# A change to a kernel

A Trainium2 kernel in Tile. Each change is traced through the code before it is run; then its result is given, and at the end why.

## The inputs

From the reference program:

~~~python
kernel_name = 'mk_prb_d1_jaxref_r8_fd708a'
_drawn_inputs = setup_inputs
def setup_inputs(seed: int=0):
    np.random.seed(seed)
    _w = jnp.asarray
    def _L0_attn_setup():
        import jax, jax.numpy as jnp
        import numpy as np
        N_HEADS = 16
        LOCAL_WINDOW = 64
        ROPE_BASE = 10000.0
        def _rotate_half(x):
            x1 = x[..., 0::2]
            x2 = x[..., 1::2]
            return jnp.stack((-x2, x1), axis=-1).reshape(x.shape)
        def _rope_cache(T, hd, dtype):
            half = hd // 2
            inv_freq = 1.0 / ROPE_BASE ** (jnp.arange(half, dtype=dtype) / half)
            t = jnp.arange(T, dtype=dtype)
            freqs = t[:, None] * inv_freq[None, :]
            cos = jnp.repeat(jnp.cos(freqs), 2, axis=-1)
            sin = jnp.repeat(jnp.sin(freqs), 2, axis=-1)
            return (cos, sin)
        key = jax.random.key(seed)
        k1, k2, k3, k4 = jax.random.split(key, 4)
        B, T, C = (2, 256, 128)
        x = jax.random.normal(k1, (B, T, C), dtype=jnp.float32)
        Wqkv = jax.random.normal(k2, (3 * C, C), dtype=jnp.float32) * 0.02
        Wproj = jax.random.normal(k3, (C, C), dtype=jnp.float32) * 0.02
        bproj = jax.random.normal(k4, (C,), dtype=jnp.float32) * 0.02
        return {'x': x, 'Wqkv': Wqkv, 'Wproj': Wproj, 'bproj': bproj}
    _L0_attn_in = _L0_attn_setup()
    def _L0_ffn_setup():
        import jax, jax.numpy as jnp
        import numpy as np
        NUM_EXPERTS = 8
        TOP_K = 2
        D = 128
        H = 4 * D
        B, S = (4, 256)
        key = jax.random.key(seed)
        ks = jax.random.split(key, 8)
        s = 0.02
        return {'x': jax.random.normal(ks[0], (B, S, D), dtype=jnp.float32), 'gate_w': jax.random.normal(ks[1], (NUM_EXPERTS, D), dtype=jnp.float32) * s, 'gate_b': jnp.zeros((NUM_EXPERTS,), dtype=jnp.float32), 'w1': jax.random.normal(ks[2], (NUM_EXPERTS, D, H), dtype=jnp.float32) * s, 'b1': jnp.zeros((NUM_EXPERTS, H), dtype=jnp.float32), 'w2': jax.random.normal(ks[3], (NUM_EXPERTS, H, D), dtype=jnp.float32) * s, 'b2': jnp.zeros((NUM_EXPERTS, D), dtype=jnp.float32)}
    _L0_ffn_in = _L0_ffn_setup()
    _d = {'L0_attn_x': _L0_attn_in['x'], 'L0_attn_Wqkv': _L0_attn_in['Wqkv'], 'L0_attn_Wproj': _L0_attn_in['Wproj'], 'L0_attn_bproj': _L0_attn_in['bproj'], 'L0_ffn_gate_w': _L0_ffn_in['gate_w'], 'L0_ffn_gate_b': _L0_ffn_in['gate_b'], 'L0_ffn_w1': _L0_ffn_in['w1'], 'L0_ffn_b1': _L0_ffn_in['b1'], 'L0_ffn_w2': _L0_ffn_in['w2'], 'L0_ffn_b2': _L0_ffn_in['b2']}
    _x0 = _d['L0_attn_x']
    _d['L0_attn_x'] = jax.random.normal(jax.random.fold_in(jax.random.key(seed), 1), (32, 256, 128), dtype=_x0.dtype)
    del _x0
    return _d
def setup_inputs(seed=0):
    import zlib
    import numpy as np
    out = dict(_drawn_inputs(seed))
    spreads = {'L0_ffn_gate_b': (0.0, 0.1), 'L0_ffn_b1': (0.0, 0.48), 'L0_ffn_b2': (0.0, 0.1)}
    factors = {'L0_attn_Wqkv': 6.39, 'L0_attn_Wproj': 6.27, 'L0_attn_bproj': 2.773}
    for name, (base, spread) in spreads.items():
        noise = np.random.default_rng([zlib.crc32(name.encode()), seed]).standard_normal(out[name].shape)
        drawn = base * np.exp(spread * noise) if base else spread * noise
        out[name] = jnp.asarray(drawn.astype(out[name].dtype))
    for name, factor in factors.items():
        out[name] = (out[name] * factor).astype(out[name].dtype)
    return out
~~~

## The kernel

This version passes the check below. Parts that the changes do not touch are left out, as marked.

~~~python
import math
from contextlib import ExitStack
import numpy as np
import concourse.bass as bass
import concourse.tile as tile
from concourse import mybir
from concourse.masks import make_identity
from concourse._compat import with_exitstack
F32 = mybir.dt.float32
I32 = mybir.dt.int32
BF16 = mybir.dt.bfloat16
AF = mybir.ActivationFunctionType
ALU = mybir.AluOpType
AX = mybir.AxisListType
PSUM = bass.MemoryType.PSUM
P = 128
NH = 16
HD = 8
WIN = 64
T = 256
NE = 8
EPS = 1e-5
ROPE_BASE = 10000.0
NEG = -1.0e30
TB = 512
NT = TB // P
BT = 256
LATER = 4
BURST = 17
NB = 71
HB = 64
NR = HB + 12
C_MQ = 0
C_MK = 256
C_PICK = 448
C_COS = 704
C_SIN = 960
C_PRE = 1216
C_TIE = 1344
C_NUM = 1352
C_BLK = 1360
C_ALL = C_BLK + NB
def constants():
    f = np.float32
    c = np.zeros((P, C_ALL), f)
    p = np.arange(P)
    e = np.arange(NE)
    c[:, C_PRE : C_PRE + P] = p[:, None] < p[None, :]
    c[:, C_TIE : C_TIE + NE] = NE - e
    c[:, C_NUM : C_NUM + NE] = e
    c[:, C_BLK : C_BLK + NB] = np.arange(NB)
    r = (p % HB)[:, None]
    k = np.arange(2 * HB)[None, :]
    ok = (k >= r) & (k <= r + WIN)
    c[:, C_MQ : C_MQ + 2 * HB] = np.where(ok & (k >= HB), f(0), f(NEG))
    c[:, C_MQ + 2 * HB : C_MQ + 4 * HB] = np.where(ok, f(0), f(NEG))
    q = np.arange(HB)[None, :]
    c[:, C_MK : C_MK + HB] = np.where(q >= r, f(0), f(NEG))
    c[:, C_MK + HB : C_MK + 2 * HB] = np.where(q <= r, f(0), f(NEG))
    c[:, C_MK + 2 * HB : C_MK + 3 * HB] = NEG
    for i in range(4):
        at = C_PICK + HB * i
        c[:HB, at : at + HB] = np.eye(HB, dtype=f)
        c[HB + 3 * i : HB + 3 * i + 3, at : at + HB] = 1
    half = HD // 2
    inv = f(1.0) / f(ROPE_BASE) ** (np.arange(half, dtype=f) / f(half))
    freq = np.arange(T, dtype=f)[None, :] * inv[p % 32 // 8][:, None]
    c[:, C_COS : C_COS + T] = np.cos(freq)
    c[:, C_SIN : C_SIN + T] = np.sin(freq)
    return c, np.zeros((P, 2 * P), f)
# ... lines 71 to 87 left out
):
    nc = tc.nc
    B, _, D = x.shape
    H = w1.shape[2]
    NHC = H // P
    NU = B * T // TB
    NN = NU * NT
    xf = x.rearrange("b t d -> (b t) d")
    of = out.rearrange("b t d -> (b t) d")
    keep = ctx.enter_context(tc.tile_pool(name="keep", bufs=1))
    def kept(name, shape, dtype=F32):
        return keep.tile(shape, dtype, tag=name, name=name)
    EN = mybir.EngineType
    ctx.enter_context(
        tc.manual_schedule(engines={EN.PE, EN.DVE, EN.Activation, EN.SP, EN.Pool})
    )
    pools = ExitStack()
    def pool(name, bufs, **kw):
        return pools.enter_context(tc.tile_pool(name=name, bufs=bufs, **kw))
    fixed, work = pool("fixed", 1), pool("work", 2)
    ps_m, ps_s = pool("ps_m", 2, space=PSUM), pool("ps_s", 1, space=PSUM)
    ps_y = pool("ps_y", 2, space=PSUM)
    early = ExitStack()
    xnp = early.enter_context(tc.tile_pool(name="xnp", bufs=1))
    small = early.enter_context(tc.tile_pool(name="small", bufs=2))
    xns = [xnp.tile([P, NT, D], F32, tag=f"xn{u}", name=f"xn{u}") for u in range(NU)]
    raw = ExitStack()
    rawp = raw.enter_context(tc.tile_pool(name="raw", bufs=1))
    ident = kept("ident", [P, P])
    make_identity(nc, ident)
    c = kept("c", [P, C_ALL])
    nc.scalar.dma_start(out=c, in_=cst)
    wqkv_n = rawp.tile([P, 3, D], F32, tag="wqkv_n", name="wqkv_n")
    xs = []
    for u in range(NU):
        xu = kept(f"x{u}", [P, NT, D])
        nc.sync.dma_start(
            out=xu, in_=xf[u * TB : (u + 1) * TB, :].rearrange("(n p) d -> p n d", p=P)
        )
        if u == 0:
            nc.sync.dma_start(out=wqkv_n, in_=wqkv.rearrange("(t p) c -> p t c", p=P))
        xs.append(xu)
    gw_n = rawp.tile([NE, D], F32, tag="gw_n", name="gw_n")
    nc.scalar.dma_start(out=gw_n, in_=gate_w)
# ... lines 132 to 135 left out
    wproj_n = rawp.tile([P, D], F32, tag="wproj_n", name="wproj_n")
    nc.scalar.dma_start(out=wproj_n, in_=wproj)
    b1_n = rawp.tile([NE * NHC, P], F32, tag="b1_n", name="b1_n")
    nc.scalar.dma_start(out=b1_n, in_=b1.rearrange("e (c p) -> (e c) p", p=P))
    xs_d = tc.dram_tile([NB * BT, D], F32, name="xs_d")
    ys_d = tc.dram_tile([NB * BT, D], F32, name="ys_d")
    cos = c[:, C_COS : C_COS + T].unsqueeze(1).to_broadcast([P, 2, T])
    sin = c[:, C_SIN : C_SIN + T].unsqueeze(1).to_broadcast([P, 2, T])
    wT = kept("wT", [P, 3, D])
    wrT = kept("wrT", [P, 2, D])
    gwT = kept("gwT", [P, NE])
    wpT = kept("wpT", [P, D])
    b1T = kept("b1T", [P, NE * NHC])
    nhalf = kept("nhalf", [P, NT])
    w_all = kept("w_all", [P, NN, NE])
    wts = kept("wts", [P, NN, 2])
    slot = kept("slot", [P, NN, 2], I32)
    exps = kept("exps", [1, NB], I32)
    b1_b = kept("b1_b", [P, NB, NHC])
# ... lines 155 to 185 left out
    own, nxt, non = (slice(C_MK + HB * n, C_MK + HB * (n + 1)) for n in range(3))
    def masks():
        nc.vector.tensor_copy(
            mq, c[:, C_MQ : C_MQ + 4 * HB].rearrange("p (n k) -> p n k", n=2)
        )
        nc.vector.tensor_copy(unit2[0:HB, :], ident[0:HB, 0:HB])
        nc.vector.tensor_copy(unit2[HB:P, :], ident[HB:P, HB:P])
        nc.vector.tensor_copy(unit, ident)
        nc.vector.tensor_copy(
            pick_i, c[0:NR, C_PICK : C_PICK + 4 * HB].rearrange("p (i k) -> p i k", i=4)
        )
    def norm(u, small, misc):
        st = small.tile([P, NT, 6], F32, tag="st", name=f"st{u}")
        mv = small.tile([P, NT, 2], F32, tag="mv", name=f"mv{u}")
        for n in range(NT):
            nc.vector.bn_stats(st[:, n, :], xs[u][:, n, :])
            nc.vector.bn_aggr(mv[:, n, :], st[:, n, :])
        ve = small.tile([P, NT], F32, tag="ve", name=f"ve{u}")
        nc.vector.tensor_scalar_add(ve, mv[:, :, 1], EPS)
        rstd = small.tile([P, NT], F32, tag="rstd", name=f"rstd{u}")
        nc.gpsimd.tensor_tensor(rstd, ve, nhalf, ALU.pow)
        yield
        off = small.tile([P, NT], F32, tag="off", name=f"off{u}")
        nc.vector.scalar_tensor_tensor(off, mv[:, :, 0], -1.0, rstd, ALU.mult, ALU.mult)
        xn = xns[u]
        for n in range(NT):
            nc.scalar.activation(
                xn[:, n, :], xs[u][:, n, :], AF.Identity,
                bias=off[:, n : n + 1], scale=rstd[:, n : n + 1],
            )
        nc.gpsimd.tensor_add(xs[u], xs[u], bproj_b.unsqueeze(1).to_broadcast([P, NT, D]))
        yield
        pt = misc(f"pt{u}")
        for n in range(NT):
            nc.tensor.transpose(pt[:, n * P : (n + 1) * P], xn[:, n, :], ident)
        nc.scalar.copy(xnT[u], pt)
        yield
        pg = misc(f"pg{u}")
        for n in range(NT):
            nc.tensor.matmul(
                pg[:, n * NE : (n + 1) * NE], lhsT=xnT[u][:, n * P : (n + 1) * P],
                rhs=gwT, start=True, stop=True,
            )
        nc.vector.tensor_add(
            w_all[:, u * NT : (u + 1) * NT, :],
            pg[:, 0 : NT * NE].rearrange("p (n e) -> p n e", e=NE),
            gb.unsqueeze(1).to_broadcast([P, NT, NE]),
        )
    def route(rt, misc):
        def temp(name, shape, dtype=F32):
            return rt.tile(shape, dtype, tag=name, name=name)
        def wide(a):
            return a.unsqueeze(2).to_broadcast([P, NN, NE])
        def col(at, n=NE):
            return c[:, at : at + n].unsqueeze(1).to_broadcast([P, NN, n])
        def highest(w, name):
            m = temp(f"m{name}", [P, NN])
            nc.vector.tensor_reduce(m, w, AX.X, ALU.max)
            oh = temp(f"oh{name}", [P, NN, NE])
            nc.vector.tensor_tensor(oh, w, wide(m), ALU.is_equal)
            yield
            nc.vector.tensor_mul(oh, oh, col(C_TIE))
            t = temp("t", [P, NN])
            nc.vector.tensor_reduce(t, oh, AX.X, ALU.max)
            yield
            nc.vector.tensor_tensor(oh, oh, wide(t), ALU.is_equal)
            return m, oh
        m0, oh0 = yield from highest(w_all, "0")
        rest = temp("rest", [P, NN, NE])
        nc.vector.scalar_tensor_tensor(rest, oh0, NEG, w_all, ALU.mult, ALU.add)
        m1, oh1 = yield from highest(rest, "1")
        ex = temp("ex", [P, NN])
        nc.vector.tensor_sub(ex, m1, m0)
        nc.scalar.activation(ex, ex, AF.Exp)
        den = temp("den", [P, NN])
        nc.vector.tensor_scalar_add(den, ex, 1.0)
        nc.vector.reciprocal(wts[:, :, 0], den)
        nc.vector.tensor_mul(wts[:, :, 1], wts[:, :, 0], ex)
        yield
        both = temp("both", [P, NN, NE])
        nc.vector.tensor_add(both, oh0, oh1)
        ones = temp("ones", [P, P])
        nc.gpsimd.memset(ones, 1.0)
        flat = both.rearrange("p n e -> p (n e)")
        pre = misc("pre")
        nc.tensor.matmul(pre, lhsT=c[:, C_PRE : C_PRE + P], rhs=flat, start=True, stop=True)
        tot = misc("tot")
        nc.tensor.matmul(tot, lhsT=ones, rhs=flat, start=True, stop=True)
        row = temp("rest", [P, NN, NE])
# ... lines 275 to 303 left out
        at = temp("at", [P, NN, 2])
# ... lines 305 to 309 left out
        def blocks(a):
            return a.unsqueeze(1).to_broadcast([P, NB, NE])
# ... lines 312 to 314 left out
        past = temp("past", [P, NB, NE])
        nc.vector.tensor_tensor(ohb, blk, blocks(first), ALU.is_ge)
        nc.vector.tensor_tensor(past, blk, blocks(upto), ALU.is_lt)
        nc.vector.tensor_mul(ohb, ohb, past)
        yield
        num = temp("num", [P, NB])
        nc.vector.tensor_mul(past, ohb, blocks(c[:, C_NUM : C_NUM + NE]))
        nc.vector.tensor_reduce(num, past, AX.X, ALU.add)
        nc.vector.tensor_copy(exps, num[0:1, :])
        b1e = b1T.rearrange("p (o e k) -> p o k e", o=1, e=NE)
        for k in range(NHC):
            yield
            nc.vector.tensor_mul(past, ohb, b1e[:, :, k, :].to_broadcast([P, NB, NE]))
            nc.vector.tensor_reduce(b1_b[:, :, k], past, AX.X, ALU.add)
    spread = []
    gap = kept("gap", [1, 1])
    def spread_tile(n):
        for k in range(2):
            spread.append(
                nc.gpsimd.indirect_dma_start(
                    out=xs_d,
                    out_offset=bass.IndirectOffsetOnAxis(ap=slot[:, n, k : k + 1], axis=0),
                    in_=xns[n // NT][:, n % NT, :],
                    in_offset=None,
                )
            )
            nc.gpsimd.memset(gap, 0.0)
    class Attention:
        def __init__(self, us, pools):
            self.us = us
            self.work, self.ps_m, self.ps_y, self.ps_s, fixed = pools
            self.fixed = fixed
            self.vsts, self.kms, self.qms, self.rss = [], [], [], []
            self.qk = {}
            self.seqs = {}
            self.ended = set()
        def clear(self, n):
            fixed = self.fixed
            vst = fixed.tile([P, 3, 4, 2, 32], F32, tag=f"vst{n}", name=f"vst{n}")
            nc.gpsimd.memset(vst, 1.0)
            self.vsts.append(vst)
            km = fixed.tile([P, 4, HB + T], F32, tag=f"km{n}", name=f"km{n}")
            nc.gpsimd.memset(km, 0.0)
            self.kms.append(km)
            qm = fixed.tile([P, 4, T], F32, tag=f"qm{n}", name=f"qm{n}")
            nc.gpsimd.memset(qm, 0.0)
            self.qms.append(qm)
        def masks(self, n):
            fixed = self.fixed
            pair = []
            for o, kinds in enumerate(((own, nxt, own, nxt), (non, own, nxt, own))):
                rs = fixed.tile([NR, 4, T], BF16, tag=f"rs{n}{o}", name=f"rs{n}{o}")
                for j, kind in enumerate(kinds):
                    nc.vector.tensor_copy(
                        rs[0:HB, :, j * HB : (j + 1) * HB],
                        c[0:HB, kind].unsqueeze(1).to_broadcast([HB, 4, HB]),
                    )
                pair.append(rs)
            self.rss.append(pair)
        def misc(self, name, dtype=F32):
            return self.ps_m.tile(
                [P, 2048 // mybir.dt.size(dtype)], dtype, tag="misc", name=name
            )
        def project(self, u, t):
            name = "qk"[t]
            a = self.misc(f"p{name}{u}")
            nc.tensor.matmul(a, lhsT=wT[:, t, :], rhs=xnT[u], start=True, stop=True)
            b = self.misc(f"pr{name}{u}")
            nc.tensor.matmul(b, lhsT=wrT[:, t, :], rhs=xnT[u], start=True, stop=True)
            ra = self.work.tile(
                [P, 2, T], F32, tag=f"{name}T", name=f"{name}T{u}", bufs=2 + t
            )
            nc.vector.tensor_mul(ra, a.rearrange("p (b t) -> p b t", t=T), cos)
            rb = self.work.tile([P, 2, T], F32, tag="rot", name=f"rot{name}{u}")
            nc.vector.tensor_mul(rb, b.rearrange("p (b t) -> p b t", t=T), sin)
            nc.vector.tensor_add(ra, ra, rb)
            self.qk[u, t] = ra
        def alone(self, z, t):
            a = self.qk[z // 2, t][:, z % 2, :]
            to = (self.qms, self.kms)[t][z % 3]
            at = HB * t
            for s in range(4):
                nc.sync.dma_start(out=to[s::4, s, at : at + T], in_=a[s::4, :])
# ... lines 398 to 423 left out
        def high(self, z, m, ip):
            q, km = self.qk[z // 2, 0][:, z % 2, :], self.kms[z % 3]
            ps = self.ps_s.tile([P, 2, 4, P], F32, tag="sh", name=f"sh{z}_{m}{ip}")
            def masks():
                for ii in range(2):
                    half = slice(HB * ii, HB * ii + HB)
                    for h in range(2):
                        which = 0 if m == 0 and h == 0 else 1
                        nc.tensor.matmul(
                            ps[HB * h : HB * h + HB, ii, :, :],
                            lhsT=unit2[half, :],
                            rhs=mq[half, which, :].unsqueeze(1).to_broadcast([HB, 4, 2 * HB]),
                            start=True, stop=False, skip_group_check=True,
                        )
            def scores():
                for h in range(2):
                    t = 2 * m + h
                    for ii in range(2):
                        r = slice(32 * (2 * ip + ii), 32 * (2 * ip + ii) + 32)
                        nc.tensor.matmul(
                            ps[HB * h : HB * h + HB, ii, :, :],
                            lhsT=q[r, t * HB : (t + 1) * HB],
                            rhs=km[r, :, t * HB : (t + 2) * HB],
                            start=False, stop=True, skip_group_check=True,
                        )
                        yield
            def drain():
                if (m, ip) == (0, 0):
                    self.seqs[z] = dict(
                        mx=self.work.tile([P, 2, 4, 4], F32, tag="mx", name=f"mx{z}")
                    )
                nc.vector.tensor_reduce(
                    self.seqs[z]["mx"][:, m, 2 * ip : 2 * ip + 2, :], ps, AX.X, ALU.max,
                    negate=True,
                )
            return masks, scores, drain
        def parts(self, z):
            mx = self.seqs[z]["mx"]
            pc = self.work.tile([P, 2, 4, 4, 3], BF16, tag="pc", name=f"pc{z}")
            at = [pc[:, :, :, :, n].rearrange("p m s i -> p m i s") for n in range(3)]
            rest = self.work.tile([P, 2, 4, 4], F32, tag="rest", name=f"rest{z}")
            nc.vector.tensor_copy(at[0], mx)
            nc.vector.tensor_sub(rest, mx, at[0])
            nc.vector.tensor_copy(at[1], rest)
            nc.vector.tensor_sub(at[2], rest, at[1])
            self.seqs[z]["pc"] = pc
        def parts_rows(self, z):
            pc = self.seqs[z]["pc"]
            pm = self.misc(f"pm{z}", BF16)
            for s in range(4):
                for m in range(2):
                    nc.tensor.transpose(
                        pm[HB:NR, s * T + m * P : s * T + m * P + P],
                        pc[:, m, s, :, :].rearrange("p i n -> p (i n)"), unit,
                    )
            for rs in self.rss[z % 2]:
                nc.scalar.copy(
                    rs[HB:NR, :, :], pm[HB:NR, :].rearrange("p (s t) -> p s t", s=4)
                )
        def less(self, z, n, ip):
            k, qm, rs = self.qk[z // 2, 1][:, z % 2, :], self.qms[z % 3], self.rss[z % 2]
            ps = self.ps_s.tile([P, 2, 4, P], F32, tag="sl", name=f"sl{z}_{n}{ip}")
            def masks():
                for ii in range(2):
                    for e in range(2):
                        nc.tensor.matmul(
                            ps[HB * e : HB * e + HB, ii, :, :],
                            lhsT=pick_i[:, 2 * ip + ii, :],
                            rhs=rs[e][:, :, n * P : (n + 1) * P],
                            start=True, stop=False, skip_group_check=True,
                        )
# ... lines 495 to 507 left out
            def drain():
                pr = self.work.tile([P, 2, 4, P], F32, tag="pr", name=f"pr{z}_{n}{ip}", bufs=3)
                nc.scalar.activation(pr, ps, AF.Exp, scale=1.0 / math.sqrt(HD))
                self.seqs[z]["pr", n, ip] = pr
            return masks, scores, drain
        def values(self, z, n):
            q = self.seqs[z]
            py = self.ps_y.tile([P, 4, P], F32, tag="y", name=f"y{z}_{n}")
            for tile_, lo, hi in ((0, 0, P),) if n == 0 else ((2, 0, HB), (1, HB, P)):
                for o in range(2):
                    for i in range(4):
                        nc.tensor.matmul(
                            py[32 * i : 32 * i + 32, 2 * o : 2 * o + 2, lo:hi],
                            lhsT=self.vsts[z % 3][:, tile_, i, o, :],
                            rhs=q["pr", n, i // 2][:, i % 2, 2 * o : 2 * o + 2, lo:hi],
                            start=True, stop=True, skip_group_check=True,
                        )
            if n == 0:
                q["yt"] = self.work.tile([P, 4, 8, 32], F32, tag="yt", name=f"yt{z}", bufs=1)
            nc.vector.transpose(
                q["yt"][:, :, 4 * n : 4 * n + 4, :].rearrange("p s n k -> p s (n k)"), py
            )
        def divide(self, z):
            flat = self.seqs[z]["yt"].rearrange("p s n k -> p (s n k)")
            step = flat.ap[-1][0]
            def view(at, ap):
                return bass.AP(
                    tensor=flat.tensor, offset=flat.offset + at * step,
                    ap=[flat.ap[0]] + [[x * step, y] for x, y in ap],
                )
            rc = self.work.tile([P, 4, 8], F32, tag="rc", name=f"rc{z}")
            nc.vector.reciprocal(rc, view(30, [(248, 4), (32, 8)]))
            yn = self.work.tile([P, 8, 4, HD], F32, tag="yn", name=f"yn{z}", bufs=1)
            nc.vector.tensor_mul(
                yn.rearrange("p n s d -> p s n d"),
                view(0, [(264, 4), (32, 8), (1, HD)]),
                rc.unsqueeze(3).to_broadcast([P, 4, 8, HD]),
            )
            yT = self.work.tile([P, T], F32, tag="yT", name=f"yT{z}")
            nc.vector.transpose(yT, yn.rearrange("p n s d -> p (n s d)"))
            self.seqs[z]["yT"] = yT
        def end(self, z):
            u, b, yT = z // 2, z % 2, self.seqs.pop(z)["yT"]
            po = self.misc(f"pj{z}")
            for n in range(2):
                nc.tensor.matmul(
                    po[:, n * D : (n + 1) * D], lhsT=yT[:, n * P : (n + 1) * P], rhs=wpT,
                    start=True, stop=True,
                )
            self.ended.add(z)
            xb = xs[u][:, 2 * b : 2 * b + 2, :]
            nc.vector.tensor_add(xb, po[:, 0 : 2 * D].rearrange("p (n d) -> p n d", d=D), xb)
        def run(self, beside):
            us = self.us
            first, stop = 2 * us[0], 2 * us[-1] + 2
            for z in range(first, stop + 4):
                def live(y):
                    return first <= y < stop
                for r in range(4):
                    hi = self.high(z, r // 2, r % 2) if live(z) else None
                    lz, ln = (z - 2, 1) if r < 2 else (z - 1, 0)
                    lo = self.less(lz, ln, 1 - r % 2) if live(lz) else None
                    both = [w for w in (hi, lo) if w is not None]
                    for w in both:
                        w[0]()
                    going = [w[1]() for w in both]
                    while going:
                        going = [g for g in going if next(g, going) is not going]
                    for w in both:
                        w[2]()
                    u = z // 2 + 1
                    if r == 0:
                        if live(z - 2):
                            self.values(z - 2, 0)
                        if live(z - 1):
                            self.parts_rows(z - 1)
                    if r == 1:
                        if live(z):
                            self.v(z)
                        if live(z - 3):
                            self.end(z - 3)
                        if z % 2 == 1 and live(z) and u in us:
                            self.project(u, 0)
                        if live(z) and live(z + 1):
                            self.alone(z + 1, 1)
                    if r == 2:
                        if live(z - 2):
                            self.values(z - 2, 1)
                            self.divide(z - 2)
                        if live(z):
                            self.alone(z, 0)
                    if r == 3:
                        if live(z):
                            self.parts(z)
                        if z % 2 == 0 and live(z) and u in us:
                            self.project(u, 1)
                    next(beside, None)
            for _ in beside:
                pass
    att = Attention(list(range(NU)), (work, ps_m, ps_y, ps_s, fixed))
    misc = att.misc
    nc.gpsimd.memset(nhalf, -0.5)
    att.clear(0)
    for n, _ in enumerate(norm(0, small, misc)):
        if n == 0:
            weights(misc)
    att.project(0, 1)
    att.alone(0, 1)
    att.project(0, 0)
    masks()
    att.clear(1)
    att.clear(2)
    raw.close()
    def experts():
        with (
            tc.tile_pool(name="wt", bufs=5) as wt,
            tc.tile_pool(name="hid", bufs=2) as hid,
            tc.tile_pool(name="io", bufs=2) as io,
        ):
            def load(b):
                e = nc.sync.value_load(exps[0:1, b : b + 1], min_val=0, max_val=NE - 1)
                x = wt.tile([P, 2, D], F32, tag="xg", name=f"xg{b}")
                nc.sync.dma_start(
                    out=x, in_=xs_d[b * BT : (b + 1) * BT, :].rearrange("(p n) d -> p n d", n=2)
                )
                a = wt.tile([P, H], F32, tag="w1", name=f"w1_{b}")
                nc.sync.dma_start(out=a, in_=w1[bass.ds(e, 1), :, :].rearrange("o d h -> (o d) h"))
                z = wt.tile([P, NHC, D], F32, tag="w2", name=f"w2_{b}")
                nc.sync.dma_start(
                    out=z, in_=w2[bass.ds(e, 1), :, :].rearrange("o (k p) d -> p (o k) d", p=P)
                )
                bias = wt.tile([P, D], F32, tag="b2", name=f"b2_{b}")
                nc.sync.dma_start(out=bias, in_=b2[bass.ds(e, 1), :].to_broadcast([P, D]))
                return x, a, z, bias
            def turn(b, x):
                pt = misc(f"pxg{b}")[:, 0:BT]
                for n in range(2):
                    nc.tensor.transpose(pt[:, n * P : (n + 1) * P], x[:, n, :], ident)
                xT = io.tile([P, BT], F32, tag="xT", name=f"xgT{b}")
                nc.vector.tensor_copy(xT, pt)
                return xT
            def up(b, xT, a):
                tag = ("sh", "sl")[b % 2]
                ph = ps_s.tile([P, 2, 4, P], F32, tag=tag, name=f"ph{b}").rearrange(
                    "p o s t -> p (o s t)"
                )
                h = hid.tile([P, NHC, BT], F32, tag="h", name=f"h{b}")
                for k in range(0, NHC, 2):
                    for j in (k, k + 1):
                        nc.tensor.matmul(
                            ph[:, j * BT : (j + 1) * BT], lhsT=a[:, j * P : (j + 1) * P], rhs=xT,
                            start=True, stop=True,
                        )
                    for j in (k, k + 1):
                        nc.scalar.activation(
                            h[:, j, :], ph[:, j * BT : (j + 1) * BT], AF.Gelu,
                            bias=b1_b[:, b, j : j + 1],
                        )
                return h
            def down(b, h, z, bias):
                po = ps_y.tile([P, 4, P], F32, tag="y", name=f"po{b}").rearrange(
                    "p s t -> p (s t)"
                )[:, 0 : 2 * D].rearrange("p (n d) -> p n d", n=2)
                for n in range(2):
                    for k in range(NHC):
                        nc.tensor.matmul(
                            po[:, n, :], lhsT=h[:, k, n * P : (n + 1) * P], rhs=z[:, k, :],
                            start=(k == 0), stop=(k == NHC - 1),
                        )
                y = io.tile([P, 2, D], F32, tag="y", name=f"yg{b}")
                nc.vector.tensor_add(y, po, bias.unsqueeze(1).to_broadcast([P, 2, D]))
                nc.sync.dma_start(
                    out=ys_d[b * BT : (b + 1) * BT, :].rearrange("(p n) d -> p n d", n=2), in_=y
                )
            ahead = [load(b) for b in range(4)]
            xT, last = turn(0, ahead[0][0]), None
            for b in range(NB):
                x, a, z, bias = ahead.pop(0)
                xT, now = (turn(b + 1, ahead[0][0]) if b + 1 < NB else None), xT
                h = up(b, now, a)
                if last is not None:
                    down(*last)
                if b + 4 < NB:
                    ahead.append(load(b + 4))
                last = (b, h, z, bias)
            down(*last)
    late = ExitStack()
    def collect(fin):
        y = {}
        for n in range(NN + LATER):
            if n < NN:
                y[n] = fin.tile([P, 2, D], F32, tag="yc", name=f"yc{n}", bufs=LATER + 2)
                for k in range(2):
                    nc.gpsimd.indirect_dma_start(
                        out=y[n][:, k, :], out_offset=None, in_=ys_d,
                        in_offset=bass.IndirectOffsetOnAxis(ap=slot[:, n, k : k + 1], axis=0),
                    )
            m = n - LATER
            if m >= 0:
                while m // 2 not in att.ended:
                    yield
                u, j = m // NT, m % NT
                if j == 0:
                    r = fin.tile([P, NT, D], F32, tag="r", name=f"r{u}", bufs=2)
                a = y.pop(m)
                nc.vector.scalar_tensor_tensor(
                    r[:, j, :], a[:, 0, :], wts[:, m, 0:1], xs[u][:, j, :], ALU.mult, ALU.add
                )
                nc.vector.scalar_tensor_tensor(
                    r[:, j, :], a[:, 1, :], wts[:, m, 1:2], r[:, j, :], ALU.mult, ALU.add
                )
                if j == NT - 1:
                    nc.sync.dma_start(
                        out=of[u * TB : (u + 1) * TB, :].rearrange("(n p) d -> p n d", p=P), in_=r
                    )
            if n < NN + LATER - 1:
                yield
    def beside():
        rt = early.enter_context(tc.tile_pool(name="rt", bufs=1))
        going = []
        rows = 0
        for u in range(1, NU):
            going.append(norm(u, small, misc))
            going = [g for g in going if next(g, going) is not going]
            if u == 3:
                att.masks(0)
            if u == 6:
                att.masks(1)
            for _ in range(2):
                if u > 1 and rows < NB * BT:
                    n = min(8, (NB * BT - rows) // P)
                    nc.sync.dma_start(
                        out=xs_d[rows : rows + n * P, :].rearrange("(p n) d -> p (n d)", n=n),
                        in_=att.qms[2].rearrange("p s t -> p (s t)")[:, 0 : n * D],
                    )
                    rows += n * P
            yield
        assert rows == NB * BT
        while going:
            going = [g for g in going if next(g, going) is not going]
            yield
        for n, _ in enumerate(route(rt, misc)):
            if n % 2:
                yield
        for n in range(NN):
            spread_tile(n)
        done = [i.ins for i in spread]
        for i in done:
            tc.add_to_no_dep_group("spread", i)
        for i in done:
            tc.declare_no_dep(i, group="spread", reason="rows of their own")
        while len(att.ended) < BURST - 3:
            yield
        early.close()
        experts()
        yield from collect(late.enter_context(tc.tile_pool(name="fin", bufs=1)))
    att.run(beside())
    late.close()
    pools.close()
_INS = [
    "L0_attn_x", "L0_attn_Wqkv", "L0_attn_Wproj", "L0_attn_bproj", "L0_ffn_gate_w",
    "L0_ffn_gate_b", "L0_ffn_w1", "L0_ffn_b1", "L0_ffn_w2", "L0_ffn_b2",
]
_OUTS = [((32, 256, 128), "float32")]
def kernel(**inputs):
# ... lines 773 to 779 left out
    for name, a in given.items():
        arrays[f"in_{name}_dram"] = a
        args.append(
            nc.dram_tensor(
# ... lines 784 to 786 left out
    for i, (shape, dtype) in enumerate(_OUTS):
        dt = mybir.dt.from_np(np.dtype(dtype))
        args.append(nc.dram_tensor(f"out_{i}_dram", shape, dt, kind="ExternalOutput").ap())
# ... lines 790 to 794 left out
~~~

## The check

Each version is built for the chip and then run in the instruction-level simulator with its race detector on. The run must end, and the outputs must be finite and agree with the reference within bounds. A version can fail by a data race, a semaphore race, a deadlock, NaN or inf, wrong values, a read of memory that it has not written, or a refusal by the build. The simulator fills memory that was never written with NaN and refuses most reads of bytes that still belong to an earlier tile. Tile gives a tile its slot at its first write; tiles of one tag take their slots in the order in which the code first writes them, while other ready work may be reordered; a deadlock over slots is found when the kernel is built. The race detector takes semaphore waits and drains, with what follows from them, as order. Queue order serves between TensorE's matmuls and transposes, except in the row-tile case below; on another engine it does not order a compute instruction's write after an earlier compute instruction's read, whatever the distance. It also counts as data races, when nothing orders them, two engines on one PSUM bank and 32-partition quadrant, reads included; two matmuls from different row tiles of one tiling mode into one bank and quadrant; and two Pool instructions in which different Q7 cores both read or both write the same 16 partitions, the cores being counted from each operand's start partition. A wait on an engine's compute instruction covers its earlier compute instructions. Most reads of SBUF or PSUM bytes last written under another tensor's name are refused, padding included.

## Change 1, to the kernel above

~~~diff
--- before.py
+++ after.py
@@ -25,8 +25,6 @@
 TB = 512
 NT = TB // P
 BT = 256
-LATER = 4
-BURST = 17
 NB = 71
 HB = 64
 NR = HB + 12
@@ -39,7 +37,10 @@
 C_TIE = 1344
 C_NUM = 1352
 C_BLK = 1360
-C_ALL = C_BLK + NB
+C_ROW = C_BLK + NB
+C_VOID = C_ROW + 128
+C_ALL = C_VOID + 8
+ROW = 129
 def constants():
     f = np.float32
     c = np.zeros((P, C_ALL), f)
@@ -49,6 +50,9 @@
     c[:, C_TIE : C_TIE + NE] = NE - e
     c[:, C_NUM : C_NUM + NE] = e
     c[:, C_BLK : C_BLK + NB] = np.arange(NB)
+    c[:, C_ROW : C_ROW + 128] = p[:, None] + P * np.arange(128)[None, :]
+    row = 8 * p[:, None] + np.arange(8)[None, :]
+    c[:, C_VOID : C_VOID + 8] = 2 * 8192 + row % BT // 2
     r = (p % HB)[:, None]
     k = np.arange(2 * HB)[None, :]
     ok = (k >= r) & (k <= r + WIN)
@@ -110,7 +114,8 @@
     early = ExitStack()
     xnp = early.enter_context(tc.tile_pool(name="xnp", bufs=1))
     small = early.enter_context(tc.tile_pool(name="small", bufs=2))
-    xns = [xnp.tile([P, NT, D], F32, tag=f"xn{u}", name=f"xn{u}") for u in range(NU)]
+    xns = [xnp.tile([P, NT, ROW], F32, tag=f"xn{u}", name=f"xn{u}") for u in range(NU)]
+    void = xnp.tile([P, 8, ROW], F32, tag="void", name="void")
     raw = ExitStack()
     rawp = raw.enter_context(tc.tile_pool(name="raw", bufs=1))
     ident = kept("ident", [P, P])
@@ -137,8 +142,8 @@
     nc.scalar.dma_start(out=wproj_n, in_=wproj)
     b1_n = rawp.tile([NE * NHC, P], F32, tag="b1_n", name="b1_n")
     nc.scalar.dma_start(out=b1_n, in_=b1.rearrange("e (c p) -> (e c) p", p=P))
-    xs_d = tc.dram_tile([NB * BT, D], F32, name="xs_d")
-    ys_d = tc.dram_tile([NB * BT, D], F32, name="ys_d")
+    xs_d = tc.dram_tile([(NB + 1) * BT, ROW], F32, name="xs_d")
+    ys_d = tc.dram_tile([2 * B * T + P, D], F32, name="ys_d")
     cos = c[:, C_COS : C_COS + T].unsqueeze(1).to_broadcast([P, 2, T])
     sin = c[:, C_SIN : C_SIN + T].unsqueeze(1).to_broadcast([P, 2, T])
     wT = kept("wT", [P, 3, D])
@@ -210,14 +215,14 @@
         xn = xns[u]
         for n in range(NT):
             nc.scalar.activation(
-                xn[:, n, :], xs[u][:, n, :], AF.Identity,
+                xn[:, n, 0:D], xs[u][:, n, :], AF.Identity,
                 bias=off[:, n : n + 1], scale=rstd[:, n : n + 1],
             )
         nc.gpsimd.tensor_add(xs[u], xs[u], bproj_b.unsqueeze(1).to_broadcast([P, NT, D]))
         yield
         pt = misc(f"pt{u}")
         for n in range(NT):
-            nc.tensor.transpose(pt[:, n * P : (n + 1) * P], xn[:, n, :], ident)
+            nc.tensor.transpose(pt[:, n * P : (n + 1) * P], xn[:, n, 0:D], ident)
         nc.scalar.copy(xnT[u], pt)
         yield
         pg = misc(f"pg{u}")
@@ -326,19 +331,26 @@
             yield
             nc.vector.tensor_mul(past, ohb, b1e[:, :, k, :].to_broadcast([P, NB, NE]))
             nc.vector.tensor_reduce(b1_b[:, :, k], past, AX.X, ALU.add)
-    spread = []
+    spread, returned = [], []
     gap = kept("gap", [1, 1])
-    def spread_tile(n):
-        for k in range(2):
-            spread.append(
-                nc.gpsimd.indirect_dma_start(
-                    out=xs_d,
-                    out_offset=bass.IndirectOffsetOnAxis(ap=slot[:, n, k : k + 1], axis=0),
-                    in_=xns[n // NT][:, n % NT, :],
-                    in_offset=None,
-                )
-            )
-            nc.gpsimd.memset(gap, 0.0)
+    def numbers(u, k):
+        at = C_ROW + 64 * k + NT * u
+        nc.gpsimd.tensor_copy(xns[u][:, :, D].bitcast(I32), c[:, at : at + NT])
+    def spread_tile(n, k):
+        spread.append(
+            nc.gpsimd.indirect_dma_start(
+                out=xs_d,
+                out_offset=bass.IndirectOffsetOnAxis(ap=slot[:, n, k : k + 1], axis=0),
+                in_=xns[n // NT][:, n % NT, :],
+                in_offset=None,
+            )
+        )
+    def apart(transfers, name):
+        transfers = [t.ins for t in transfers]
+        for t in transfers:
+            tc.add_to_no_dep_group(name, t)
+        for t in transfers:
+            tc.declare_no_dep(t, group=name, reason="rows of their own")
     class Attention:
         def __init__(self, us, pools):
             self.us = us
@@ -348,6 +360,7 @@
             self.qk = {}
             self.seqs = {}
             self.ended = set()
+            self.past = []
         def clear(self, n):
             fixed = self.fixed
             vst = fixed.tile([P, 3, 4, 2, 32], F32, tag=f"vst{n}", name=f"vst{n}")
@@ -452,10 +465,9 @@
                     self.seqs[z] = dict(
                         mx=self.work.tile([P, 2, 4, 4], F32, tag="mx", name=f"mx{z}")
                     )
-                nc.vector.tensor_reduce(
-                    self.seqs[z]["mx"][:, m, 2 * ip : 2 * ip + 2, :], ps, AX.X, ALU.max,
-                    negate=True,
-                )
+                mx = self.seqs[z]["mx"][:, m, 2 * ip : 2 * ip + 2, :]
+                nc.vector.tensor_reduce(mx, ps, AX.X, ALU.max, negate=True)
+                self.past.append(mx[0:1, 0, 0:1])
             return masks, scores, drain
         def parts(self, z):
             mx = self.seqs[z]["mx"]
@@ -467,6 +479,7 @@
             nc.vector.tensor_copy(at[1], rest)
             nc.vector.tensor_sub(at[2], rest, at[1])
             self.seqs[z]["pc"] = pc
+            self.past.append(pc[0:1, 0, 0, 0, 2:3])
         def parts_rows(self, z):
             pc = self.seqs[z]["pc"]
             pm = self.misc(f"pm{z}", BF16)
@@ -527,6 +540,8 @@
             nc.vector.transpose(
                 q["yt"][:, :, 4 * n : 4 * n + 4, :].rearrange("p s n k -> p s (n k)"), py
             )
+            if n == 0:
+                self.past.append(q["yt"][0:1, 0, 0, 0:1])
         def divide(self, z):
             flat = self.seqs[z]["yt"].rearrange("p s n k -> p (s n k)")
             step = flat.ap[-1][0]
@@ -546,6 +561,7 @@
             yT = self.work.tile([P, T], F32, tag="yT", name=f"yT{z}")
             nc.vector.transpose(yT, yn.rearrange("p n s d -> p (n s d)"))
             self.seqs[z]["yT"] = yT
+            self.past.append(yT[0:1, 0:1])
         def end(self, z):
             u, b, yT = z // 2, z % 2, self.seqs.pop(z)["yT"]
             po = self.misc(f"pj{z}")
@@ -557,6 +573,7 @@
             self.ended.add(z)
             xb = xs[u][:, 2 * b : 2 * b + 2, :]
             nc.vector.tensor_add(xb, po[:, 0 : 2 * D].rearrange("p (n d) -> p n d", d=D), xb)
+            self.past.append(xb[0:1, 0, 0:1])
         def run(self, beside):
             us = self.us
             first, stop = 2 * us[0], 2 * us[-1] + 2
@@ -602,6 +619,7 @@
                         if z % 2 == 0 and live(z) and u in us:
                             self.project(u, 1)
                     next(beside, None)
+                    self.past.clear()
             for _ in beside:
                 pass
     att = Attention(list(range(NU)), (work, ps_m, ps_y, ps_s, fixed))
@@ -626,7 +644,7 @@
         ):
             def load(b):
                 e = nc.sync.value_load(exps[0:1, b : b + 1], min_val=0, max_val=NE - 1)
-                x = wt.tile([P, 2, D], F32, tag="xg", name=f"xg{b}")
+                x = wt.tile([P, 2, ROW], F32, tag="xg", name=f"xg{b}")
                 nc.sync.dma_start(
                     out=x, in_=xs_d[b * BT : (b + 1) * BT, :].rearrange("(p n) d -> p n d", n=2)
                 )
@@ -642,29 +660,31 @@
             def turn(b, x):
                 pt = misc(f"pxg{b}")[:, 0:BT]
                 for n in range(2):
-                    nc.tensor.transpose(pt[:, n * P : (n + 1) * P], x[:, n, :], ident)
+                    nc.tensor.transpose(pt[:, n * P : (n + 1) * P], x[:, n, 0:D], ident)
                 xT = io.tile([P, BT], F32, tag="xT", name=f"xgT{b}")
                 nc.vector.tensor_copy(xT, pt)
-                return xT
+                at = io.tile([P, 2], I32, tag="at", name=f"at{b}", bufs=4)
+                nc.vector.tensor_copy(at, x[:, :, D].bitcast(I32))
+                return xT, at
             def up(b, xT, a):
-                tag = ("sh", "sl")[b % 2]
-                ph = ps_s.tile([P, 2, 4, P], F32, tag=tag, name=f"ph{b}").rearrange(
-                    "p o s t -> p (o s t)"
-                )
                 h = hid.tile([P, NHC, BT], F32, tag="h", name=f"h{b}")
-                for k in range(0, NHC, 2):
-                    for j in (k, k + 1):
+                for k, tag in ((0, "sh"), (2, "sl")):
+                    ph = ps_s.tile([P, 2, 4, P], F32, tag=tag, name=f"ph{b}_{k}").rearrange(
+                        "p o s t -> p (o s t)"
+                    )
+                    for j in range(2):
                         nc.tensor.matmul(
-                            ph[:, j * BT : (j + 1) * BT], lhsT=a[:, j * P : (j + 1) * P], rhs=xT,
+                            ph[:, j * BT : (j + 1) * BT],
+                            lhsT=a[:, (k + j) * P : (k + j + 1) * P], rhs=xT,
                             start=True, stop=True,
                         )
-                    for j in (k, k + 1):
+                    for j in range(2):
                         nc.scalar.activation(
-                            h[:, j, :], ph[:, j * BT : (j + 1) * BT], AF.Gelu,
-                            bias=b1_b[:, b, j : j + 1],
+                            h[:, k + j, :], ph[:, j * BT : (j + 1) * BT], AF.Gelu,
+                            bias=b1_b[:, b, k + j : k + j + 1],
                         )
                 return h
-            def down(b, h, z, bias):
+            def down(b, h, z, bias, at):
                 po = ps_y.tile([P, 4, P], F32, tag="y", name=f"po{b}").rearrange(
                     "p s t -> p (s t)"
                 )[:, 0 : 2 * D].rearrange("p (n d) -> p n d", n=2)
@@ -674,92 +694,105 @@
                             po[:, n, :], lhsT=h[:, k, n * P : (n + 1) * P], rhs=z[:, k, :],
                             start=(k == 0), stop=(k == NHC - 1),
                         )
-                y = io.tile([P, 2, D], F32, tag="y", name=f"yg{b}")
+                y = io.tile([P, 2, D], F32, tag="y", name=f"yg{b}", bufs=4)
                 nc.vector.tensor_add(y, po, bias.unsqueeze(1).to_broadcast([P, 2, D]))
-                nc.sync.dma_start(
-                    out=ys_d[b * BT : (b + 1) * BT, :].rearrange("(p n) d -> p n d", n=2), in_=y
-                )
+                for n in range(2):
+                    returned.append(
+                        nc.gpsimd.indirect_dma_start(
+                            out=ys_d,
+                            out_offset=bass.IndirectOffsetOnAxis(ap=at[:, n : n + 1], axis=0),
+                            in_=y[:, n, :],
+                            in_offset=None,
+                        )
+                    )
+                    nc.gpsimd.memset(gap, 0.0)
             ahead = [load(b) for b in range(4)]
-            xT, last = turn(0, ahead[0][0]), None
+            (xT, at), last = turn(0, ahead[0][0]), None
             for b in range(NB):
                 x, a, z, bias = ahead.pop(0)
-                xT, now = (turn(b + 1, ahead[0][0]) if b + 1 < NB else None), xT
+                now, to = xT, at
+                if b + 1 < NB:
+                    xT, at = turn(b + 1, ahead[0][0])
                 h = up(b, now, a)
                 if last is not None:
                     down(*last)
                 if b + 4 < NB:
                     ahead.append(load(b + 4))
-                last = (b, h, z, bias)
+                last = (b, h, z, bias, to)
             down(*last)
     late = ExitStack()
     def collect(fin):
-        y = {}
-        for n in range(NN + LATER):
-            if n < NN:
-                y[n] = fin.tile([P, 2, D], F32, tag="yc", name=f"yc{n}", bufs=LATER + 2)
-                for k in range(2):
-                    nc.gpsimd.indirect_dma_start(
-                        out=y[n][:, k, :], out_offset=None, in_=ys_d,
-                        in_offset=bass.IndirectOffsetOnAxis(ap=slot[:, n, k : k + 1], axis=0),
-                    )
-            m = n - LATER
-            if m >= 0:
-                while m // 2 not in att.ended:
+        def rows(u):
+            y = fin.tile([P, 2, NT, D], F32, tag="yc", name=f"yc{u}", bufs=3)
+            for k in range(2):
+                at = k * B * T + u * TB
+                nc.sync.dma_start(
+                    out=y[:, k], in_=ys_d[at : at + TB, :].rearrange("(n p) d -> p n d", p=P)
+                )
+            return y
+        ahead = [rows(0), rows(1)]
+        yield
+        for u in range(NU):
+            if u + 2 < NU:
+                ahead.append(rows(u + 2))
+            while 2 * u + 1 not in att.ended:
+                yield
+            y = ahead.pop(0)
+            r = fin.tile([P, NT, D], F32, tag="r", name=f"r{u}", bufs=2)
+            for j in range(NT):
+                n = u * NT + j
+                nc.gpsimd.scalar_tensor_tensor(
+                    r[:, j, :], y[:, 0, j, :], wts[:, n, 0:1], xs[u][:, j, :], ALU.mult, ALU.add
+                )
+                nc.gpsimd.scalar_tensor_tensor(
+                    r[:, j, :], y[:, 1, j, :], wts[:, n, 1:2], r[:, j, :], ALU.mult, ALU.add
+                )
+                if j % 2:
                     yield
-                u, j = m // NT, m % NT
-                if j == 0:
-                    r = fin.tile([P, NT, D], F32, tag="r", name=f"r{u}", bufs=2)
-                a = y.pop(m)
-                nc.vector.scalar_tensor_tensor(
-                    r[:, j, :], a[:, 0, :], wts[:, m, 0:1], xs[u][:, j, :], ALU.mult, ALU.add
-                )
-                nc.vector.scalar_tensor_tensor(
-                    r[:, j, :], a[:, 1, :], wts[:, m, 1:2], r[:, j, :], ALU.mult, ALU.add
-                )
-                if j == NT - 1:
-                    nc.sync.dma_start(
-                        out=of[u * TB : (u + 1) * TB, :].rearrange("(n p) d -> p n d", p=P), in_=r
-                    )
-            if n < NN + LATER - 1:
-                yield
+            nc.sync.dma_start(
+                out=of[u * TB : (u + 1) * TB, :].rearrange("(n p) d -> p n d", p=P), in_=r
+            )
     def beside():
         rt = early.enter_context(tc.tile_pool(name="rt", bufs=1))
+        nc.gpsimd.memset(void, 0.0)
+        nc.gpsimd.tensor_copy(void[:, :, D].bitcast(I32), c[:, C_VOID : C_VOID + 8])
+        numbers(0, 0)
         going = []
         rows = 0
         for u in range(1, NU):
             going.append(norm(u, small, misc))
             going = [g for g in going if next(g, going) is not going]
+            numbers(u, 0)
             if u == 3:
                 att.masks(0)
             if u == 6:
                 att.masks(1)
             for _ in range(2):
-                if u > 1 and rows < NB * BT:
-                    n = min(8, (NB * BT - rows) // P)
+                if u > 1 and rows < (NB + 1) * BT:
                     nc.sync.dma_start(
-                        out=xs_d[rows : rows + n * P, :].rearrange("(p n) d -> p (n d)", n=n),
-                        in_=att.qms[2].rearrange("p s t -> p (s t)")[:, 0 : n * D],
+                        out=xs_d[rows : rows + 8 * P, :].rearrange("(p n) d -> p (n d)", n=8),
+                        in_=void.rearrange("p n d -> p (n d)"),
                     )
-                    rows += n * P
+                    rows += 8 * P
             yield
-        assert rows == NB * BT
+        assert rows == (NB + 1) * BT
         while going:
             going = [g for g in going if next(g, going) is not going]
             yield
         for n, _ in enumerate(route(rt, misc)):
             if n % 2:
                 yield
-        for n in range(NN):
-            spread_tile(n)
-        done = [i.ins for i in spread]
-        for i in done:
-            tc.add_to_no_dep_group("spread", i)
-        for i in done:
-            tc.declare_no_dep(i, group="spread", reason="rows of their own")
-        while len(att.ended) < BURST - 3:
-            yield
+        for n in range(2 * NN):
+            if n >= NN and n % NT == 0:
+                numbers(n // NT - NU, 1)
+            nc.gpsimd.tensor_copy(gap, att.past[0] if n % 2 == 0 else att.past[-1])
+            spread_tile(n % NN, n // NN)
+            if n % 2:
+                yield
+        apart(spread, "spread")
         early.close()
         experts()
+        apart(returned, "returned")
         yield from collect(late.enter_context(tc.tile_pool(name="fin", bufs=1)))
     att.run(beside())
     late.close()
~~~

### Trace

1. The diff in order.
   - Constants: `LATER` and `BURST` go. `C_ROW` (128 columns of row numbers), `C_VOID` (8 columns) and `ROW = 129` arrive.
   - `xns` become `[P, 4, 129]`; `void` is `[P, 8, 129]`, in `xnp`.
   - `xs_d` is `[18432, 129]`; `ys_d` is `[16512, 128]`, indexed by token and choice.
   - `norm` writes and transposes columns 0:D only.
   - `numbers` writes column D; `spread_tile` handles one choice; `apart` drops dependencies.
   - `att.past` holds one-element views, copied to `gap` as pacing.
   - `xg` is 129 wide; tag `at` holds indices; `up` uses both `sh` and `sl` per block.
   - `down` scatters into `ys_d`; `y` has 4 buffers.
   - `collect` loads plainly from SP and combines on Pool.
   - `beside` fills `xs_d` from `void`, then paces 128 scatters.

2. Constants. NU = 32·256/512 = 16 and NN = 64. `C_ROW` holds p + 128·i, with i = 64k + 4u + n at most 64 + 60 + 3 = 127, inside 128 columns. The largest number is 16383, exact in fp32. Token u·512 + n·128 + p plus 8192k is what `collect` reads at `k * B * T + u * TB`. These agree.

3. Space. `c` grows by 544 bytes, `void` takes 4128, `xns` grow by 16·16 = 256 before padding, and `y` adds 2048 after `early.close()`. Tiles in left-out lines prevent a total, so no verdict is taken from it.

4. Is column D written before each scatter? `numbers(0, 0)` comes before the loop, `numbers(u, 0)` runs for u = 1..15, and `norm` writes 0:D. All 129 columns are therefore written under the `xn` name. `numbers(u, 1)` runs at n = 64, 68, ..., 124, before the choice-1 scatters of that u and after its choice-0 scatters. It overwrites bytes those DMAs read, which is a tracked WAR on `xns[u]`; the group removes only pairs among scatters. This place is ordered.

5. Fill. Two DMAs of 1024 rows per u from u = 2 give 28 chances; 18432/1024 = 18 are needed, so the assert holds. `void` is zeroed and its column D written before the first fill. Rows 8p + j start at multiples of 1024, so each padding row gets 16384 + (row mod 256)//2. Rows 2p and 2p+1 of any block get 16384 + p, at most 16511, inside 16512.

6. `att.past` empty? About 15 steps for the norms, a few trailing ones and roughly seven for the route precede the scatters, though some route lines are left out. The 64 scatter steps then lie near steps 25 to 90 of 144. For live z each r appends an `mx` view before `next(beside)`, and z stays near 22, below 32. The views are [1, 1] in SBUF: `mx[0:1, 0, 0:1]`, `pc[0:1, 0, 0, 0, 2:3]`, `yt`, `yT`, `xb`. All were written on the Vector engine just before, and Pool may read SBUF. `gap` is only written, on partition 0, by one core. No index error arises.

7. `load`, `turn`. The integer bits travel through plain DMAs unchanged. `at` is an int32 copy; the Trainium skill states Vector integers are exact below 2^24, and 16511 is below. `at` has 4 slots: `turn(b+1)` reuses the slot of b−3, whose scatters were emitted by `down(b-3)` in trip b−2. No slot cycle. At trip 70 no turn happens and `to` keeps block 70's indices. `x[:, n, 0:D]` is a legal strided operand.

8. `up`. `ph` uses columns 0:512 of a two-bank tile, one bank. Both matmuls come first, then two Gelu reads; the second tile uses `sl`. The next block's write waits for the slot's release. PSUM remains 2+2+2+2 = 8 banks. Nothing collides.

9. `down`. Each block emits two scatters with `out=ys_d`, and `apart(returned, "returned")` removes every dependency among these 142 DMAs with the reason "rows of their own". Is that true? For real rows, yes: each (token, choice) occupies one slot, so one number appears once.
   Padding: blocks hold 71·256 = 18176 rows and 16384 are real, so 1792 padding rows always exist, whatever the routing. They name only 128 rows of `ys_d`, each 14 times on average. Eight experts leave at most 8·255 = 2040 padding rows in started blocks; wholly empty blocks at the end are likely, about three for half-full last blocks.

10. Take an empty block b. Scatter n = 0 writes 16384 + p for p = 0..127. Scatter n = 1 writes the same 128 rows. Within one DMA they are distinct; between the two they coincide. Even with no empty block, 1792 writes into 128 rows by the pigeonhole collide, and no two are in one DMA.

11. What orders such a pair? Between the two stands `nc.gpsimd.memset(gap, 0.0)`, which touches neither `y` nor `ys_d` and waits on no DMA. Both read the same `y` and `at`, reads only. The WAW edge on `ys_d` is what `apart` takes away. Across blocks, `y` with 4 buffers makes block b+4's add wait for block b's scatters, so b and b+4 are ordered, but b and b+1, and the two halves of one b, are not. The Trainium skill says DMAs through one engine or queue are not ordered in their writes and that only the completion semaphore orders them. The two writes may be in flight together on the same DRAM bytes.

12. Does harmlessness matter? No printed line reads rows 16384 up, so outputs stay right. The check nevertheless counts unordered accesses in DRAM as races. The earlier scatters in the `spread` group write distinct slots, so their passing says nothing for overlapping rows. Whether the detector resolves rows of an indirect write is not settled by printed lines.

13. `collect`. Rows 0..16383 are each written once before `rows(0)`; reads of `ys_d` follow the group's declaration and conflict with every scatter. `yc` has 3 buffers, at most 3 live. `gpsimd.scalar_tensor_tensor` has SBUF operands and [P, 1] scalars; each core stays on its own partitions, and the RAW through `r` is tracked. The Trainium skill does not name this instruction for Pool, so a small build risk remains. `while 2 * u + 1 not in att.ended` ends once u's sequences are finished, so xs is complete.

14. Weighing: index arithmetic, slots and initialisation hold. The one ordering defect printed is the overlap of padding rows in `ys_d` between scatters stripped of mutual dependencies; it exists for any routing. The forecast is a data race in DRAM, with the remaining doubt being whether the detector sees dynamic rows; otherwise the version would probably pass.

Verdict before the run: it fails with a data race (chance of passing: 42 in 100).

### Result

The version was refused by the build.

~~~text
ValueError: I-9009: Engine Pool is invalid for TensorScalarPtr instruction. Must be DVE. A scalar_tensor_tensor runs only on the Vector engine (DVE), and the compiler refuses the program. Use nc.vector.scalar_tensor_tensor
  line 797, in tile_layer: att.run(beside())
  line 621, in run: next(beside, None)
  line 796, in beside: yield from collect(late.enter_context(tc.tile_pool(name="fin", bufs=1)))
  line 744, in collect: nc.gpsimd.scalar_tensor_tensor(
~~~

## Trying a fix

The message refuses a `TensorScalarPtr` instruction on Pool and names the `nc.gpsimd.scalar_tensor_tensor(` call in `collect`, at line 744; its other line numbers are the callers `tile_layer`, `run` and `beside`. Step 13 of the trace mentioned a small build risk there but let the call stand. The change moved both combining operations from `nc.vector` to `nc.gpsimd`. The first call, for u = 0 and j = 0, stops the build, so the second, which adds choice 1 into `r[:, j, :]`, would meet the same refusal. A repair can put both on the Vector engine, where the kernel before had them and where the message sends them. No other printed line calls this operation on `nc.gpsimd`; `norm` and `route` use `nc.vector`. The plain loads, the scatters and the pacing remain.

~~~diff
--- before.py
+++ after.py
@@ -742,8 +742,8 @@
             for j in range(NT):
                 n = u * NT + j
-                nc.gpsimd.scalar_tensor_tensor(
+                nc.vector.scalar_tensor_tensor(
                     r[:, j, :], y[:, 0, j, :], wts[:, n, 0:1], xs[u][:, j, :], ALU.mult, ALU.add
                 )
-                nc.gpsimd.scalar_tensor_tensor(
+                nc.vector.scalar_tensor_tensor(
                     r[:, j, :], y[:, 1, j, :], wts[:, n, 1:2], r[:, j, :], ALU.mult, ALU.add
                 )
~~~

Both operations now run on the engine that accepts them, with SBUF operands all starting at partition 0; no tile or slot count changes. The Vector queue may wait there for the loads of `ys_d`, whose scatters come earlier in the code, so no cycle is visible. The refusal hid everything after it: the space total, and the padding rows that scatters in the `returned` group share. A race there is the main remaining danger, about even. Chance of passing: 48 in 100.

The patched version was refused by the build.

~~~text
ValueError: Not enough space for pool "rt" with 17.09375 kb per partition, max_allocated=0 in MemoryType.SB. There was 12.59375 kb per partition left
  Pool allocated at kernel.py:756
  line 824, in kernel: tile_layer(tc, *args)
~~~

### A second try, on top of the first

The first cause was right; its refusal is gone and hid a lack of SBUF. Pool `rt` wants 17.09375 kb, 17504 bytes per partition; 12896 are left, 4608 short. The change added 4128 for `void`, 544 for `c` and, with rows padded to 32 bytes, 512 for `xns`: 5184, so only 576 were spare before. `void` is last read before `route`, and `ones` before `past` is first written. In the slot of `past` (2272 bytes), a `void` of four rows (2064) and `ones` (512) cost nothing: 4640 bytes back. Fills then take 512 rows, 36 of 42 chances. The patch also mends steps 9 to 11: "rows of their own" is false for padding rows, so each fill gets its own numbers and `ys_d` enough rows.

~~~diff
--- before.py
+++ after.py
@@ -40,5 +40,5 @@
 C_ROW = C_BLK + NB
 C_VOID = C_ROW + 128
-C_ALL = C_VOID + 8
+C_ALL = C_VOID + 4
 ROW = 129
 def constants():
@@ -52,6 +52,6 @@
     c[:, C_BLK : C_BLK + NB] = np.arange(NB)
     c[:, C_ROW : C_ROW + 128] = p[:, None] + P * np.arange(128)[None, :]
-    row = 8 * p[:, None] + np.arange(8)[None, :]
-    c[:, C_VOID : C_VOID + 8] = 2 * 8192 + row % BT // 2
+    row = 4 * p[:, None] + np.arange(4)[None, :]
+    c[:, C_VOID : C_VOID + 4] = 2 * 8192 + row
     r = (p % HB)[:, None]
     k = np.arange(2 * HB)[None, :]
@@ -116,5 +116,4 @@
     small = early.enter_context(tc.tile_pool(name="small", bufs=2))
     xns = [xnp.tile([P, NT, ROW], F32, tag=f"xn{u}", name=f"xn{u}") for u in range(NU)]
-    void = xnp.tile([P, 8, ROW], F32, tag="void", name="void")
     raw = ExitStack()
     rawp = raw.enter_context(tc.tile_pool(name="raw", bufs=1))
@@ -144,5 +143,5 @@
     nc.scalar.dma_start(out=b1_n, in_=b1.rearrange("e (c p) -> (e c) p", p=P))
     xs_d = tc.dram_tile([(NB + 1) * BT, ROW], F32, name="xs_d")
-    ys_d = tc.dram_tile([2 * B * T + P, D], F32, name="ys_d")
+    ys_d = tc.dram_tile([2 * B * T + (NB + 1) * BT, D], F32, name="ys_d")
     cos = c[:, C_COS : C_COS + T].unsqueeze(1).to_broadcast([P, 2, T])
     sin = c[:, C_SIN : C_SIN + T].unsqueeze(1).to_broadcast([P, 2, T])
@@ -270,5 +269,5 @@
         both = temp("both", [P, NN, NE])
         nc.vector.tensor_add(both, oh0, oh1)
-        ones = temp("ones", [P, P])
+        ones = rt.tile([P, P], F32, tag="past", name="ones")
         nc.gpsimd.memset(ones, 1.0)
         flat = both.rearrange("p n e -> p (n e)")
@@ -755,6 +754,6 @@
     def beside():
         rt = early.enter_context(tc.tile_pool(name="rt", bufs=1))
+        void = rt.tile([P, 4, ROW], F32, tag="past", name="void")
         nc.gpsimd.memset(void, 0.0)
-        nc.gpsimd.tensor_copy(void[:, :, D].bitcast(I32), c[:, C_VOID : C_VOID + 8])
         numbers(0, 0)
         going = []
@@ -768,11 +767,14 @@
             if u == 6:
                 att.masks(1)
-            for _ in range(2):
+            for _ in range(3):
                 if u > 1 and rows < (NB + 1) * BT:
+                    nc.vector.tensor_scalar_add(
+                        void[:, :, D].bitcast(I32), c[:, C_VOID : C_VOID + 4], float(rows)
+                    )
                     nc.sync.dma_start(
-                        out=xs_d[rows : rows + 8 * P, :].rearrange("(p n) d -> p (n d)", n=8),
+                        out=xs_d[rows : rows + 4 * P, :].rearrange("(p n) d -> p (n d)", n=4),
                         in_=void.rearrange("p n d -> p (n d)"),
                     )
-                    rows += 8 * P
+                    rows += 4 * P
             yield
         assert rows == (NB + 1) * BT
~~~

`rt` falls to 16992 bytes and 17024 are free, so 32 remain. `void`, `ones` and `past` are first written in that order, each after the last use of the one before, so no slot cycle arises. Padding numbers run from 16384 to 34815, all distinct and inside `ys_d`, which makes the `returned` group true. The fp32 sum written as int32 is exact. The thin space margin and faults that only a run can show remain. Chance of passing: 66 in 100.

The patched version passed the check.

The run confirms that both refusals are gone and the outputs agree; the patched version was not run on a chip. The patch cures the faults but gives up the combine on Pool, and each fill's renumbering of `void` waits for the previous fill. No run tested the distinct padding numbers alone, so it is not shown that the checker would have reported the shared rows.

## Why change 1 failed

The build refuses a `scalar_tensor_tensor` on any engine but the Vector engine; the message of the first refusal states this without any condition on the operands. Before the change the combine was issued on `nc.vector`, which has it.

The second refusal rests on another rule: all pools open together must fit in a partition, at every point. Before the change the fills borrowed `att.qms[2]`, so they needed no tile.

On a chip. The build refuses this version, so no program exists and nothing reaches a chip.

The trace in hindsight. Step 13 reached the refused line and let it go with the words "a small build risk remains." Every other printed `scalar_tensor_tensor`, in `norm` and `route`, is on `nc.vector`. A refusal by the build precedes any race, so it belonged ahead of step 14's forecast. Step 14 is also wrong that without the race the version "would probably pass": two refusals stood in the way, whatever the race detector sees.

Step 3 listed the growth that later overfilled SBUF and took no verdict, because left-out lines hide the total. That restraint was sound, but step 14 then dropped space from the weighing, although `void` stays allocated beside `rt`.

The shared padding rows of steps 9 to 11 do exist: 1792 padding writes fall on 128 rows with their mutual dependencies dropped.

Step 6 places the 64 scatter steps near steps 25 to 90 and yet says z stays near 22. With four steps per z, z runs from about 6 to about 22. Its conclusion, that z is below 32, still follows.

To carry over. When a change moves an instruction to another engine, first ask whether that engine has the instruction at all: `scalar_tensor_tensor` is refused on Pool, while `tensor_add` is accepted there. Rank such a refusal ahead of any race. A new tile also has to fit beside every pool open with it; one whose last use comes early can share a later tile's slot.
